# A change to a kernel

A Trainium2 kernel in Tile. Each change is traced through the code before it is run; then its result is given, and at the end why.

## The inputs

From the reference program:

~~~python
kernel_name = 'mk_cond_resid_d2_seqx_r8_66e575'
~~~

The reference program's inputs, by name, type and shape:

~~~text
x: float32 [8, 128, 512]
itok_B_0_15: int32 [8]
itok_Bx16_0_63: int32 [8, 16]
itok_B_207_1644: int32 [8]
L0_cond_weight: float32 [16, 512, 512]
L1_cond_Wq: float32 [4096, 512]
L1_cond_Wk: float32 [1024, 512]
L1_cond_Wv: float32 [1024, 512]
L1_cond_Wo: float32 [512, 4096]
L1_cond_q_norm_w: float32 [128]
L1_cond_k_norm_w: float32 [128]
L1_cond_k_cache: float32 [64, 32, 8, 128]
L1_cond_v_cache: float32 [64, 32, 8, 128]
~~~

## The kernel

This version passes the check below.

~~~python
import math
from contextlib import ExitStack
import numpy as np
import concourse.bass as bass
import concourse.tile as tile
from concourse import mybir
from concourse.masks import make_identity
from concourse._compat import with_exitstack
FP = mybir.dt.float32
I32 = mybir.dt.int32
AF = mybir.ActivationFunctionType
ALU = mybir.AluOpType
AX = mybir.AxisListType
PSUM = bass.MemoryType.PSUM
P = 128
B = 8
S = 128
HID = 512
KC = HID // P
D = 128
HQ, HK = 32, 8
REP = HQ // HK
PAGES, PSIZE, NPP = 64, 32, 16
L = NPP * PSIZE
LC = L // P
LA = L + S
Q4 = P // 4
NC = LA // P
QK = LA // 4
NADAPT = 16
G = 4
GK = HK // G
GQ = HQ // G
THETA = 10000.0
EPS = 1e-6
SCALE = 1.0 / float(np.sqrt(D))
FAR = 1e30
TWO_PI_1 = 6.28125
TWO_PI_2 = math.floor((2 * math.pi - TWO_PI_1) * 2**20) / 2**20
TWO_PI_3 = 2 * math.pi - TWO_PI_1 - TWO_PI_2
ROUND = 1.5 * 2**23
PI_BELOW = 3.1415925
@with_exitstack
def lora_then_paged_attention(
    ctx: ExitStack,
    tc: tile.TileContext,
    x: bass.AP,
    adapter_ids: bass.AP,
    block_table: bass.AP,
    seqlens: bass.AP,
    lora_w: bass.AP,
    wq: bass.AP,
    wk: bass.AP,
    wv: bass.AP,
    wo: bass.AP,
    q_norm_w: bass.AP,
    k_norm_w: bass.AP,
    k_cache: bass.AP,
    v_cache: bass.AP,
    inv_freq: bass.AP,
    out: bass.AP,
):
    nc = tc.nc
    H2 = D // 2
    GW = GK * D
    def pool(name, bufs=1, **kw):
        return ctx.enter_context(tc.tile_pool(name=name, bufs=bufs, **kw))
    const = pool("const")
    wts = pool("wts")
    stage = pool("stage", 3)
    facing = pool("facing", 2)
    lora = pool("lora")
    cache = pool("cache")
    values_p = pool("values", 2)
    news = pool("news", 3)
    work = pool("work")
    probs = pool("probs", 3)
    turned = pool("turned", 2)
    pts = pool("pts")
    small = pool("small", 2)
    xch = pool("xch", 3, space=bass.MemoryType.DRAM)
    ps_sc = pool("ps_sc", 2, space=PSUM)
    ps_mm = pool("ps_mm", 4, space=PSUM)
    ctx.enter_context(tc.manual_schedule())
    acc = [const.tile([P, HID], FP, name=f"acc_{b}") for b in range(B)]
    x1T = [const.tile([P, KC, S], FP, name=f"x1T_{b}") for b in range(B)]
    def load_x(b, eng=None):
        (eng or nc.sync).dma_start(out=acc[b], in_=x[b])
    load_x(0, nc.scalar)
    t = work.tile([P, 4, 4, Q4], FP, tag="tq1", name="row_f")
    row_f = t.rearrange("p a h q -> p (a h q)")[0:1, :]
    t = work.tile([P, 4, S], I32, tag="oT0", name="row_i")
    row_i = t.rearrange("p a s -> p (a s)")[0:1, :]
    NB = 4 * B * LC
    at_len, at_ivf, at_bt, at_ids, at_wn = 0, B, B + H2, B + H2 + NB, B + H2 + NB + B
    parts = (slice(0, at_bt), slice(at_bt, at_wn + 2 * D))
    def load_row(eng, to, lo, src):
        eng.dma_start(out=to[:, lo : lo + src.shape[-1]], in_=src)
    load_row(nc.scalar, row_f, at_ivf, inv_freq.unsqueeze(0))
    load_row(nc.scalar, row_i, at_len, seqlens.unsqueeze(0))
    def weight_rows(kind, g, n, m=1):
        if kind == "kv":
            src = wk if n < 2 else wv
            lo = g * GW + (n % 2) * P
            return src[lo : lo + m * P, :]
        if kind in ("q0", "q1"):
            lo = (g * GQ + 4 * int(kind[1])) * D + n * P
            return wq[lo : lo + m * P, :]
        half = int(kind[1])
        lo = (g * GQ + 4 * half) * D
        return wo[n * P : (n + m) * P, lo : lo + 4 * D]
    raw = {}
    first = {}
    for kind, pl, tag in (("kv", turned, "tp"), ("lora", turned, "tp"), ("q0", pts, "pT")):
        t = pl.tile([P, 4, REP, QK], FP, tag=tag, name=f"raw_{kind}")
        first[kind] = t.rearrange("p a r k -> p (a r k)")[:, 0 : 4 * HID]
    t = wts.tile([P, 4, 4, 4, Q4], FP, tag="o1", name="raw_q1")
    first["q1"] = t.rearrange("p n b c j -> p (n b c j)")
    def load_first(kind, n, m, eng):
        eng.dma_start(
            out=first[kind][:, n * 512 : (n + m) * 512].rearrange("p (n i) -> p n i", n=m),
            in_=weight_rows(kind, 0, n, m).rearrange("(n p) i -> p n i", p=P),
        )
        for k in range(n, n + m):
            raw[kind, 0, k] = first[kind][:, k * 512 : (k + 1) * 512]
    lraw = {}
    def load_lora(b, dst, parts=1):
        n = nc.values_load(
            adapter_ids.unsqueeze(0)[:, b : b + 1],
            engines=[mybir.EngineType.SP],
            min_val=0,
            max_val=NADAPT - 1,
            skip_runtime_bounds_check_because="an adapter's number is below the number of adapters",
        )
        lraw[b] = dst
        for k in range(parts):
            js = slice(4 * k // parts, 4 * (k + 1) // parts)
            nc.sync.dma_start(
                out=dst.rearrange("p (j i) -> p j i", j=4)[:, js, :],
                in_=lora_w[bass.ds(n, 1), :, :].rearrange("m (p j) i -> p (m j) i", j=4)[:, js, :],
            )
    def lora_tile(b):
        t = lora.tile([P, 4, REP, QK], FP, tag="raw", name=f"lraw_{b}")
        return t.rearrange("p a r k -> p (a r k)")[:, 0 : 4 * HID]
    load_first("kv", 0, 2, nc.sync)
    load_first("kv", 2, 2, nc.scalar)
    load_lora(0, first["lora"], 2)
    load_first("q0", 0, 4, nc.sync)
    for n in (0, 2):
        load_first("q1", n, 2, nc.sync)
    load_x(1)
    load_lora(1, lora_tile(1))
    load_x(2)
    for k in range(2):
        for n in range(4):
            t = (acc, x1T)[k][B - 4 + n]
            raw[f"o{k}", 0, n] = t if k == 0 else t.rearrange("p c s -> p (c s)")
            nc.sync.dma_start(out=raw[f"o{k}", 0, n], in_=weight_rows(f"o{k}", 0, n))
    pages = work.tile([P, 4, S], FP, tag="oT1", name="pages").rearrange("p h d -> p (h d)")
    ones = pages[0:1, 2 * NB : 2 * NB + P]
    nc.gpsimd.memset(ones, 1.0)
    ident = const.tile([P, P], FP, name="ident")
    make_identity(nc, ident)
    load_row(nc.gpsimd, row_i, at_bt, block_table.rearrange("b n -> (b n)").unsqueeze(0))
    load_row(nc.gpsimd, row_i, at_ids, adapter_ids.unsqueeze(0))
    load_row(nc.gpsimd, row_f, at_wn, k_norm_w.unsqueeze(0))
    load_row(nc.gpsimd, row_f, at_wn + D, q_norm_w.unsqueeze(0))
    wn = const.tile([P, 2, D], FP, name="wn")
    par = const.tile([P, 1], I32, name="par")
    nc.gpsimd.iota(par, pattern=[[0, 1]], base=0, channel_multiplier=1)
    inner = const.tile([P, 1], FP, name="inner")
    quad = const.tile([P, 1], FP, name="quad")
    for a in range(4):
        rows = slice(Q4 * a, Q4 * a + Q4)
        nc.gpsimd.iota(
            inner[rows, :],
            pattern=[[0, 1]],
            base=0,
            channel_multiplier=1,
            allow_small_or_imprecise_dtypes=True,
        )
        nc.gpsimd.memset(quad[rows, :], float(a))
    key_no = const.tile([P, 4, LC, Q4], FP, name="key_no")
    nc.gpsimd.iota(
        key_no,
        pattern=[[1, 4], [P, LC], [4, Q4]],
        base=0,
        channel_multiplier=0,
        allow_small_or_imprecise_dtypes=True,
    )
    mhalf = const.tile([P, GQ + GK], FP, name="mhalf")
    nc.gpsimd.memset(mhalf, -0.5)
    mask = const.tile([P, 4, NC, Q4], FP, name="mask")
    nc.gpsimd.memset(mask[:, :, LC, :], 0.0)
    lora_ix = const.tile([P, B], I32, name="lora_ix")
    lora_rows = lora_w.rearrange("m (p j) i -> (m p) (j i)", j=4)
    def gather_lora(b):
        lraw[b] = lora_tile(b)
        nc.gpsimd.indirect_dma_start(
            out=lraw[b],
            out_offset=None,
            in_=lora_rows,
            in_offset=bass.IndirectOffsetOnAxis(ap=lora_ix[:, b : b + 1], axis=0),
        )
    steps = [(g, b) for g in range(G) for b in range(B)]
    last = len(steps) - 1
    by_pe = {(0, 0), (0, 1), (1, 0), (last, 0), (last, 1)}
    TR = 0.11
    turns_at = {}
    def at(i, s, early, f, n=4):
        turns_at.setdefault((i + s // 8, s % 8), []).append((early, n * TR, f))
    for i, (g, b) in enumerate(steps):
        if i == 0:
            at(i, 2, False, lambda: turn_q(0, 1))
            at(i, 7, False, lambda: turn_q(1, 0))
            for n, h in enumerate((7, 8, 9, 10)):
                at(i, h, False, lambda n=n: turn_weights(("o1", 0, n)))
        if i == last:
            at(i - 1, 6, False, lambda: turn_q(last, 0))
            at(i, 2, True, lambda: turn_q(last, 1))
        for j, n, slot in ((0, i - 1, 6), (1, i, 2)):
            if (i, 0) in by_pe and i:
                at(n, slot, bool(j), lambda i=i, j=j: turn_k(i, j), 1)
            elif i:
                at(n, slot + 1 - j, True, lambda i=i, j=j: copy_k(i, j), 0)
            elif j:
                at(n, slot, True, lambda: turn_k(0, 1), 1)
        if g == 0 and b + 2 < B:
            at(i, 0, True, lambda b=b: turn_x(b + 2))
            for c in range(KC):
                at(i, c if i else c + 2, False, lambda b=b, c=c: turn_lora(b + 2, c))
            at(i, 8 if i else 9, True, lambda b=b: turn_x1(b + 2))
    for turns in turns_at.values():
        turns.sort(key=lambda t: not t[0])
    turns_of, turn_when, reads_at = [], {}, {}
    def read_at(slot, key):
        reads_at.setdefault(slot, []).append(key)
    for g in range(1, G):
        before = 8 * B * (g - 1)
        for k, kind in enumerate(("kv", "q0", "q1")):
            for n in range(4):
                turn_when[before + 9 + 5 * (4 * k + n) // 2] = len(turns_of)
                turns_of.append((kind, g, n))
                read_at(before + 8 * (B - 2) + (2, 4, 6)[k] + n, (kind, g, n))
        for n, slot in enumerate((39, 42, 45, 62, 64, 66, 68, 70)):
            key = (f"o{n // 4}", g, n % 4)
            turn_when[before + slot] = len(turns_of)
            turns_of.append(key)
            read_at(8 * (B * g + 1) + n - n // 4 * 3, key)
    loaded = [0]
    def load_next(eng=nc.scalar):
        if loaded[0] < len(turns_of):
            key = turns_of[loaded[0]]
            loaded[0] += 1
            t = stage.tile([P, 512], FP, tag="st", name="st_{}_{}_{}".format(*key))
            eng.dma_start(out=t, in_=weight_rows(*key))
            raw[key] = t
    val_ix = const.tile([P, G, B * LC], I32, name="val_ix")
    key_ix = const.tile([P, G, B * LC], I32, name="key_ix")
    rows_of = {}
    def row_parts():
        sel = const.tile([P, 3], FP, name="sel")
        for k in range(3):
            nc.vector.tensor_scalar(sel[:, k : k + 1], inner, 8.0 * (k + 1), None, ALU.is_ge)
        sk = const.tile([P, 1], FP, name="sk")
        nc.vector.scalar_tensor_tensor(
            out=sk, in0=inner, scalar=4.0, in1=quad, op0=ALU.mult, op1=ALU.add
        )
        for k in range(3):
            nc.vector.scalar_tensor_tensor(
                out=sk, in0=sel[:, k : k + 1], scalar=-32.0, in1=sk, op0=ALU.mult, op1=ALU.add
            )
        nc.vector.tensor_scalar(sk, sk, float(G), None, ALU.mult)
        sv = const.tile([P, 1], FP, name="sv")
        nc.vector.tensor_scalar(sv, inner, float(G), None, ALU.mult)
        temp = pages
        bt_f = temp[:, 0 : 4 * B * LC].rearrange("p (c q) -> p c q", q=4)
        rows_of.update(sel=sel, sk=sk, sv=sv, bt_f=bt_f)
        for k, name in enumerate(("key", "step", "val")):
            rows_of[name] = temp[:, (4 + k) * B * LC : (5 + k) * B * LC]
    def row_numbers():
        sel, sk, bt_f = (rows_of[n] for n in ("sel", "sk", "bt_f"))
        key, step = (rows_of[n] for n in ("key", "step"))
        for k in range(3):
            nc.gpsimd.tensor_tensor(step, bt_f[:, :, k + 1], bt_f[:, :, k], ALU.subtract)
            nc.gpsimd.tensor_scalar(step, step, sel[:, k : k + 1], 1.0, ALU.mult, ALU.mult)
            nc.gpsimd.tensor_tensor(key, key if k else bt_f[:, :, 0], step, ALU.add)
        nc.gpsimd.tensor_scalar(key, key, float(PSIZE * G), sk, ALU.mult, ALU.add)
        first_table(key_ix, "key")
    def row_values():
        sv, bt_f, val = (rows_of[n] for n in ("sv", "bt_f", "val"))
        for r in range(4):
            rows = slice(32 * r, 32 * r + 32)
            nc.gpsimd.tensor_scalar(
                val[rows, :], bt_f[rows, :, r], float(PSIZE * G), sv[rows, :], ALU.mult, ALU.add
            )
        first_table(val_ix, "val")
    def row_tables(groups):
        for g in groups:
            nc.vector.tensor_scalar(key_ix[:, g, :], rows_of["key"], float(g), None, ALU.add)
            nc.vector.tensor_scalar(val_ix[:, g, :], rows_of["val"], float(g), None, ALU.add)
    def first_table(ix, name):
        nc.gpsimd.tensor_scalar(ix[:, 0, :], rows_of[name], 0.0, 1.0, ALU.add, ALU.mult)
    CW = const.tile([P, 2, B, D], FP, name="CW")
    SW = const.tile([P, 2, B, D], FP, name="SW")
    len_f = const.tile([P, B], FP, name="len_f")
    rope = {}
    def table_set(func):
        nc.scalar.activation(rope["one"], rope["one"], func)
    rope["one"] = const.tile([P, 1], FP, name="one")
    nc.gpsimd.memset(rope["one"], 0.0)
    def spread(k):
        t = ps_mm.tile([P, HID], FP, tag="mm", name=f"spread_{k}")
        n = parts[k].stop - parts[k].start
        nc.tensor.matmul(t[:, 0:n], lhsT=ones, rhs=row_f[:, parts[k]], start=True, stop=True)
        return t
    def rope_angles():
        nc.vector.tensor_copy(row_f[:, 0:B], row_i[:, 0:B])
        row = spread(0)
        nc.vector.tensor_copy(len_f, row[:, 0:B])
        par_f = rope["par"] = const.tile([P, 1], FP, name="par_f")
        nc.vector.tensor_copy(par_f, par)
        pos = const.tile([P, B], FP, name="pos")
        nc.vector.tensor_scalar(pos, len_f, par_f, None, ALU.add)
        def temp(tag):
            n = 4 + GK if tag in ("q0", "tq0") else 4
            t = work.tile([P, n, D], FP, tag=tag, name=f"rope_{tag}")
            return t[:, 0:4, :].rearrange("p h (u d) -> p (h u) d", u=2)
        ang, turns, sin, cos = temp("q0"), temp("q1"), temp("tq0"), temp("sw")
        nc.vector.tensor_tensor(
            ang,
            pos.unsqueeze(2).to_broadcast([P, B, H2]),
            row[:, at_ivf : at_ivf + H2].unsqueeze(1).to_broadcast([P, B, H2]),
            ALU.mult,
        )
        nc.vector.tensor_scalar(turns, ang, 1.0 / (2 * math.pi), ROUND, ALU.mult, ALU.add)
        nc.vector.tensor_scalar(turns, turns, ROUND, None, ALU.subtract)
        for part in (TWO_PI_1, TWO_PI_2, TWO_PI_3):
            nc.vector.scalar_tensor_tensor(
                out=ang, in0=turns, scalar=-part, in1=ang, op0=ALU.mult, op1=ALU.add
            )
        nc.vector.tensor_scalar(ang, ang, PI_BELOW, -PI_BELOW, ALU.min, ALU.max)
        rope.update(ang=ang, sin=sin, cos=cos)
    def row_rest():
        nc.vector.tensor_copy(row_f[:, at_bt:at_wn], row_i[:, at_bt:at_wn])
        row = spread(1)
        nc.vector.tensor_copy(rows_of["bt_f"].rearrange("p c q -> p (c q)"), row[:, 0:NB])
        nc.vector.scalar_tensor_tensor(
            out=lora_ix,
            in0=row[:, NB : NB + B],
            scalar=float(HID // 4),
            in1=rope["par"].to_broadcast([P, B]),
            op0=ALU.mult,
            op1=ALU.add,
        )
        for n in range(2):
            lo = at_wn - at_bt + (1 - n) * D
            nc.scalar.copy(wn[:, n, :], row[:, lo : lo + D])
    def rope_sin():
        ang, sin, cos = rope["ang"], rope["sin"], rope["cos"]
        nc.scalar.activation(sin, ang, AF.Sin)
        nc.scalar.activation(cos, ang, AF.Abs)
    def rope_cos():
        cos = rope["cos"]
        nc.vector.tensor_scalar(cos, cos, -1.0, math.pi / 2, ALU.mult, ALU.add)
        nc.scalar.activation(cos, cos, AF.Sin)
        table_set(AF.Exp)
    def rope_table(n):
        sin, cos = rope["sin"], rope["cos"]
        if n == 0:
            nc.vector.tensor_scalar(wn[:, 0, :], wn[:, 0, :], -SCALE, None, ALU.mult)
        w1 = wn[:, n, 0:H2].unsqueeze(1).to_broadcast([P, B, H2])
        w2 = wn[:, n, H2:D].unsqueeze(1).to_broadcast([P, B, H2])
        nc.vector.tensor_tensor(SW[:, n, :, H2:D], sin, w1, ALU.mult)
        nc.vector.scalar_tensor_tensor(
            out=SW[:, n, :, 0:H2], in0=sin, scalar=-1.0, in1=w2, op0=ALU.mult, op1=ALU.mult
        )
        nc.vector.tensor_tensor(CW[:, n, :, 0:H2], cos, w1, ALU.mult)
        nc.vector.tensor_tensor(CW[:, n, :, H2:D], cos, w2, ALU.mult)
    pending, later, to_write = [], [], []
    UNIT = 0.86
    def transposed(name, blocks, dsts, copy=None, spare=False):
        if spare:
            t = ps_sc.tile([P, 1024], FP, tag="sc", name=name)[:, 0:HID]
        else:
            t = ps_mm.tile([P, HID], FP, tag="mm", name=name)
        t = t.rearrange("p (c n) -> p c n", c=4)
        for j, blk in enumerate(blocks):
            nc.tensor.transpose(t[:, j, :], blk, ident)
        for dst, lo, n in dsts:
            (copy or nc.scalar.copy)(dst, t[:, lo : lo + n, :])
    def chunks(ap):
        return [ap[:, c * P : (c + 1) * P] for c in range(KC)]
    wT = {}
    def turn_weights(key, copy=nc.scalar.copy):
        kind, a, n = key
        if kind not in wT:
            wT[kind] = wts.tile([P, 4, 4, 4, Q4], FP, tag=kind, name=f"w_{kind}_{a}")
        t = ps_mm.tile([P, HID], FP, tag="mm", name="wt_{}_{}_{}".format(*key))
        rows = raw.pop(key)
        for c in range(KC):
            nc.tensor.transpose(t[:, c * P : (c + 1) * P], rows[:, c * P : (c + 1) * P], ident)
        copy(
            wT[kind][:, n, :, :, :].rearrange("p b c j -> p c b j"),
            t.rearrange("p (c b j) -> p c b j", c=4, b=4),
        )
    def weights_of(kind, c):
        return wT[kind].rearrange("p n b c j -> p (n b) c j")[:, :, c, :]
    w_dram = {}
    def send_weights(kind, a, n):
        t = facing.tile([P, 4, 4, Q4], FP, tag="tw", name=f"tw_{kind}_{a}_{n}")
        nc.vector.transpose(t, raw.pop((kind, a, n)).rearrange("p (c i a) -> p a c i", c=4, a=4))
        if n == 0:
            w_dram[kind, a] = xch.tile([4, 4, P, 4 * Q4], FP, tag=f"xw_{kind}", name=f"xw_{kind}_{a}")
        return lambda: nc.scalar.dma_start(
            out=w_dram[kind, a][n].rearrange("b (i a) x -> (b i) (a x)", a=4),
            in_=t.rearrange("p a c j -> p (a c j)"),
        )
    def receive_weights(kind, a, n):
        if n == 0:
            wT[kind] = wts.tile([P, 4, 4, 4, Q4], FP, tag=kind, name=f"w_{kind}_{a}")
        nc.scalar.dma_start(
            out=wT[kind][:, n, :, :, :].rearrange("p b c j -> p b (c j)"),
            in_=w_dram[kind, a][n].rearrange("b p x -> p b x"),
        )
    def turn_lora(b, c, copy=None, spare=False):
        if c == 0:
            wT["lora"] = lora.tile([P, KC, 4, P], FP, tag="wT", name=f"wT_{b}")
        rows = lraw[b].rearrange("p (j i) -> p j i", j=4)
        transposed(
            f"lw_{b}_{c}",
            [rows[:, j, c * P : (c + 1) * P] for j in range(4)],
            [(wT["lora"][:, c, :, :], 0, 4)],
            copy,
            spare,
        )
    def turn_lora_row(b, j, copy):
        if j == 0:
            wT["lora"] = lora.tile([P, KC, 4, P], FP, tag="wT", name=f"wT_{b}")
        rows = lraw[b].rearrange("p (j i) -> p j i", j=4)
        transposed(f"lw_{b}_{j}", chunks(rows[:, j, :]), [(wT["lora"][:, :, j, :], 0, 4)], copy)
    def turn_x(b, copy=None):
        transposed(f"x_{b}", chunks(acc[b]), [(x1T[b], 0, 4)], copy)
    def turn_x1(b, copy=None):
        transposed(f"x1_{b}", chunks(acc[b]), [(x1T[b], 0, 4)], copy)
    def group(name, pieces, after, width=HID):
        y = [None]
        def piece(k, operands):
            if k == 0:
                if len(pending) > 1:
                    run(pending)
                y[0] = ps_mm.tile([P, HID], FP, tag="mm", name=name)[:, 0:width]
            lhsT, rhs = operands()
            nc.tensor.matmul(y[0], lhsT=lhsT, rhs=rhs, start=(k == 0), stop=(k == len(pieces) - 1))
            if k == len(pieces) - 1:
                after(y[0])
        return [(UNIT, lambda k=k, o=o: piece(k, o)) for k, o in enumerate(pieces)]
    def add_to_acc(b, store=False, half=None):
        cols = slice(0, HID) if half is None else slice(256 * half, 256 * half + 256)
        def after(y):
            def add():
                nc.vector.tensor_tensor(acc[b][:, cols], y, acc[b][:, cols], ALU.add)
                if store:
                    (nc.scalar if half else nc.sync).dma_start(
                        out=out[b][:, cols], in_=acc[b][:, cols]
                    )
            pending.append(add)
        return after
    def lora_y(b):
        def after(y):
            def add():
                a = acc[b].rearrange("s (p j) -> s j p", j=4)
                nc.vector.tensor_tensor(a, y.rearrange("s (j p) -> s j p", j=4), a, ALU.add)
            pending.append(add)
        return group(
            f"y_{b}",
            [
                lambda c=c: (x1T[b][:, c, :], wT["lora"][:, c, :, :].rearrange("k j p -> k (j p)"))
                for c in range(KC)
            ],
            after,
        )
    k_rows = k_cache.rearrange("n s (g h) d -> (n s g) (h d)", g=G)
    v_rows = v_cache.rearrange("n s (g h) d -> (n s g) (h d)", g=G)
    class Step:
        def __init__(self):
            self.kT, self.qT, self.q, self.pT, self.oT = {}, {}, {}, {}, {}
            self.scaled = set()
    st = [Step() for _ in steps]
    def gather(i, dst, src, rows, c):
        g, b = steps[i]
        at = b * LC + c
        nc.gpsimd.indirect_dma_start(
            out=dst[:, c, :],
            out_offset=None,
            in_=src,
            in_offset=bass.IndirectOffsetOnAxis(ap=rows[:, g, at : at + 1], axis=0),
        )
    def gather_k(i, c):
        s = st[i]
        if c == 0:
            s.kc = cache.tile([P, LC, GW], FP, tag="kc", name=f"kc_{i}")
        gather(i, s.kc, k_rows, key_ix, c)
    def gather_v(i, c):
        s = st[i]
        if c == 0:
            s.vc = values_p.tile([P, LC, GW], FP, tag="vc", name=f"vc_{i}")
        gather(i, s.vc, v_rows, val_ix, c)
    def make_mask(i):
        b = steps[i][1]
        nc.vector.tensor_scalar(
            mask[:, :, 0:LC, :], key_no, len_f[:, b : b + 1], FAR, ALU.is_ge, ALU.mult
        )
    def rotate(i, y, dst, ss, table, n, between=None):
        b = steps[i][1]
        heads = GK if table else 4
        t = y[:, 0 : heads * D].rearrange("p (h d) -> p h d", d=D)
        sq = work.tile([P, D], FP, tag="sq", name=f"sq_{i}_{table}")
        for h in range(heads):
            nc.scalar.activation(
                sq, t[:, h, :], AF.Square, scale=float(D) ** -0.5, accum_out=ss[:, h : h + 1]
            )
        sw = work.tile([P, 4, D], FP, tag="sw", name=f"sw_{i}_{table}")
        turned_order = i > 0 and (i, n) in by_pe
        cw = dst
        if turned_order and table:
            cw = sw[:, 2 : 2 + heads, :]
        elif turned_order:
            cw = work.tile([P, 4 if n else 4 + GK, D], FP, tag=f"tq{n}", name=f"cw_{i}_{n}")
            cw = cw[:, 0:4, :]
        nc.vector.tensor_tensor(
            cw, t, CW[:, table, b, :].unsqueeze(1).to_broadcast([P, heads, D]), ALU.mult
        )
        for lo, hi in ((0, H2), (H2, 0)):
            nc.vector.tensor_tensor(
                sw[:, 0:heads, lo : lo + H2],
                t[:, :, hi : hi + H2],
                SW[:, table, b, lo : lo + H2].unsqueeze(1).to_broadcast([P, heads, H2]),
                ALU.mult,
            )
        if between:
            between()
        if turned_order:
            nc.gpsimd.tensor_tensor(
                dst.rearrange("p h (i a) -> p h a i", a=4),
                cw.rearrange("p h (a i) -> p h a i", a=4),
                sw[:, 0:heads, :].rearrange("p h (a i) -> p h a i", a=4),
                ALU.add,
            )
        else:
            add = nc.gpsimd if i or table else nc.vector
            add.tensor_tensor(dst, cw, sw[:, 0:heads, :], ALU.add)
    def norm_scales(i, n, width):
        s = st[i]
        ss = s.ss[n]
        rs = small.tile([P, 6], FP, tag=f"rs{n}", name=f"rs_{i}_{n}")
        nc.gpsimd.tensor_scalar(ss[:, 0:width], ss[:, 0:width], EPS, 1.0, ALU.add, ALU.mult)
        nc.gpsimd.tensor_tensor(rs[:, 0:width], ss[:, 0:width], mhalf[:, 0:width], ALU.pow)
        def rest():
            for h in range(4):
                q = s.q[n][:, h, :]
                nc.scalar.activation(q, q, AF.Identity, scale=rs[:, h : h + 1])
            if n == 0:
                for j in range(GK):
                    nc.vector.tensor_scalar(
                        s.k[:, j, :], s.k[:, j, :], rs[:, 4 + j : 5 + j], None, ALU.mult
                    )
            s.scaled.add(n)
            if (i, n) not in by_pe:
                later.append(lambda: send_q(i, n))
        pending.append(rest)
    def project(i, what):
        g, b = steps[i]
        s = st[i]
        def after_kv(y):
            s.q[0] = work.tile([P, 4 + GK, D], FP, tag="q0", name=f"q_{i}_0")
            s.k = s.q[0][:, 4 : 4 + GK, :]
            s.vn = news.tile([P, GW], FP, tag="vn", name=f"vn_{i}")
            s.ss = [
                small.tile([P, 6], FP, tag=f"ss{n}", name=f"ss_{i}_{n}") for n in range(2)
            ]
            def rest():
                nc.scalar.copy(s.vn, y[:, GW : 2 * GW])
                rotate(i, y, s.k, s.ss[0][:, 4:6], 1, 0)
            pending.append(rest)
        def after_q(n):
            def after(y):
                if n:
                    s.q[n] = work.tile([P, 4, D], FP, tag=f"q{n}", name=f"q_{i}_{n}")
                def rest():
                    rotate(
                        i,
                        y,
                        s.q[n][:, 0:4, :],
                        s.ss[n][:, 0:4],
                        0,
                        n,
                        lambda: norm_scales(i, n, 6 if n == 0 else 4),
                    )
                pending.append(rest)
            return after
        after = after_kv if what == "kv" else after_q(int(what[1]))
        return group(
            f"pj_{i}_{what}",
            [lambda c=c: (x1T[b][:, c, :], weights_of(what, c)) for c in range(KC)],
            after,
        )
    def turn_kc(i, j, copy=None):
        s = st[i]
        s.kT[j] = work.tile([P, 4, NC, Q4], FP, tag=f"kT{j}", name=f"kT_{i}_{j}")
        t = ps_mm.tile([P, HID], FP, tag="mm", name=f"kct_{i}_{j}")
        t = t.rearrange("d (c a i) -> d c a i", c=LC, a=4)
        for c in range(LC):
            nc.tensor.transpose(
                t[:, c, :, :].rearrange("d a i -> d (a i)"), s.kc[:, c, j * D : (j + 1) * D], ident
            )
        (copy or nc.scalar.copy)(s.kT[j][:, :, 0:LC, :].rearrange("d a c i -> d c a i"), t)
    def turn_k(i, j, copy=None):
        s = st[i]
        t = ps_mm.tile([P, HID], FP, tag="mm", name=f"kt_{i}_{j}")
        t = t[:, 0:P].rearrange("d (i a) -> d i a", a=4)
        nc.tensor.transpose(t.rearrange("d i a -> d (i a)"), s.k[:, j, :], ident)
        (copy or nc.scalar.copy)(s.kT[j][:, :, LC, :].rearrange("d a i -> d i a"), t)
    def copy_k(i, j):
        s = st[i]
        nc.scalar.copy(
            s.kT[j][:, :, LC, :].rearrange("d a (b i) -> d a b i", b=4),
            s.qT[0][:, :, 4 + j, :].rearrange("d b (i a) -> d a b i", a=4),
        )
    def qT_tile(i, n):
        heads = 4 if n else 4 + GK
        return work.tile([P, 4, heads, Q4], FP, tag=f"qT{n}", name=f"qT_{i}_{n}")
    def turn_q(i, n, copy=None):
        s = st[i]
        assert n in s.scaled
        s.qT[n] = qT_tile(i, n)
        t = ps_mm.tile([P, HID], FP, tag="mm", name=f"qt_{i}_{n}")
        for h in range(4):
            nc.tensor.transpose(t[:, h * S : (h + 1) * S], s.q[n][:, h, :], ident)
        (copy or nc.scalar.copy)(
            s.qT[n][:, :, 0:4, :].rearrange("d b h q -> d h b q"), t.rearrange("d (h b q) -> d h b q", h=4, b=4)
        )
    to_read = []
    def exchange(dst, src):
        for b in range(4):
            nc.sync.dma_start(
                out=dst[:, b, :].unsqueeze(1), in_=src[Q4 * b : Q4 * b + Q4, :, :]
            )
    def send_k(i):
        s = st[i]
        tk = s.tk = work.tile([P, 4, GK, LC * Q4], FP, tag="tk", name=f"tk_{i}")
        for j in range(GK):
            nc.vector.transpose(
                tk[:, :, j, :].rearrange("p a (c k) -> p a c k", c=LC),
                s.kc[:, :, j * D : (j + 1) * D].rearrange("p c (a d) -> p a c d", a=4),
            )
    def move_k(i, j):
        s = st[i]
        s.kT[j] = work.tile([P, 4, NC, Q4], FP, tag=f"kT{j}", name=f"kT_{i}_{j}")
        exchange(s.kT[j][:, :, 0:LC, :].rearrange("d b c k -> d b (c k)"), s.tk[:, :, j, :])
    def send_q(i, n):
        s = st[i]
        heads = 4 if n else 4 + GK
        tq = work.tile([P, 4, heads, Q4], FP, tag=f"tq{n}", name=f"tq_{i}_{n}")
        nc.vector.transpose(tq, s.q[n].rearrange("p h (a d) -> p a h d", a=4))
        def move():
            s.qT[n] = qT_tile(i, n)
            exchange(
                s.qT[n].rearrange("d b h q -> d b (h q)"), tq.rearrange("p a h q -> p a (h q)")
            )
        to_read.append((now[0], 0, move))
    now = [0]
    def values(i, j, at_once=False):
        s = st[i]
        def operands(c):
            pT = s.pT[j].rearrange("p b r (c q) -> p c (b r) q", c=NC)
            v = s.vc[:, c, :] if c < LC else s.vn
            return v[:, j * D : (j + 1) * D], pT[:, c, :, :]
        def after(o):
            s.oT[j] = work.tile([P, REP, S], FP, tag=f"oT{j}", name=f"oT_{i}_{j}")
            def copy():
                nc.scalar.copy(s.oT[j].rearrange("p h s -> p (h s)"), o)
            if at_once:
                copy()
            else:
                pending.append(copy)
        return group(f"o_{i}_{j}", [lambda c=c: operands(c) for c in range(NC)], after)
    def output(i, half=None):
        g, b = steps[i]
        s = st[i]
        cols = slice(0, 16) if half is None else slice(8 * half, 8 * half + 8)
        return group(
            f"out_{i}",
            [
                lambda h=h: (s.oT[h // 4][:, h % 4, :], weights_of(f"o{h // 4}", h % 4)[:, cols, :])
                for h in range(GQ)
            ],
            add_to_acc(b, g == G - 1, half),
            HID if half is None else HID // 2,
        )
    class Unit:
        pass
    def turn_p(u, r):
        if r == 0:
            u.tp = turned.tile([P, 4, REP, QK], FP, tag="tp", name=f"tp_{u.i}_{u.j}")
        nc.vector.transpose(u.tp[:, :, r, :], u.p.pop(r).rearrange("q (a k) -> q a k", a=4))
    def turn_p_pe(u, r):
        if r == 0:
            u.pT = turned.tile([P, 4, REP, QK], FP, tag="tp", name=f"pT_{u.i}_{u.j}")
            st[u.i].pT[u.j] = u.pT
        t = ps_sc.tile([P, 1024], FP, tag="sc", name=f"pt_{u.i}_{r}")
        p = u.p.pop(r)
        for c in range(NC):
            nc.tensor.transpose(t[:, c * P : (c + 1) * P], p[:, c * P : (c + 1) * P], ident)
        nc.scalar.copy(
            u.pT[:, :, r, :].rearrange("p b (c q) -> p c b q", c=NC),
            t[:, 0:LA].rearrange("p (c b q) -> p c b q", c=NC, b=4),
        )
    def move(u):
        pl, tag = (lora, "raw") if u.j and u.i >= B - 3 else (pts, "pT")
        pT = pl.tile([P, 4, REP, QK], FP, tag=tag, name=f"pT_{u.i}_{u.j}")
        exchange(pT.rearrange("p b r k -> p b (r k)"), u.tp.rearrange("p a r k -> p a (r k)"))
        st[u.i].pT[u.j] = pT
    def run(queue):
        calls = list(queue)
        queue.clear()
        for f in calls:
            f()
    both = [0]
    def either(dst, src):
        both[0] += 1
        if both[0] % 2:
            nc.scalar.copy(dst, src)
        else:
            nc.vector.tensor_copy(dst, src)
    def flush(pieces=()):
        for _, f in pieces:
            f()
        while pending:
            run(pending)
    on_act, on_vec = nc.scalar.copy, nc.vector.tensor_copy
    row_parts()
    table_set(AF.Sin)
    rope_angles()
    turn_x(0, on_act)
    for n in (2, 3, 0, 1):
        turn_weights(("kv", 0, n), on_act)
    rope_sin()
    row_rest()
    for j in range(4):
        turn_lora_row(0, j, (on_act, on_vec)[j % 2])
    row_numbers()
    for c in range(LC):
        gather_k(0, c)
    row_values()
    rope_cos()
    for _, f in lora_y(0):
        f()
    rope_table(1)
    for n in range(2):
        turn_weights(("q0", 0, n), on_act)
    flush()
    for n in range(2, 4):
        turn_weights(("q0", 0, n), on_act)
    turn_x1(0, on_vec)
    for n in range(2):
        turn_weights(("q1", 0, n), on_act)
    make_mask(0)
    for _, f in project(0, "kv"):
        f()
    rope_table(0)
    run(pending)
    for _, f in project(0, "q0"):
        f()
    run(pending)
    for j in range(GK):
        turn_kc(0, j, on_vec)
    for n in range(2, 4):
        turn_weights(("q1", 0, n), on_act)
    run(pending)
    for c in range(LC):
        gather_k(1, c)
    row_tables(range(1, G))
    for _, f in project(0, "q1"):
        f()
    turn_x(1, on_vec)
    for c in range(KC):
        turn_lora(1, c, on_vec if c % 2 else on_act, True)
    gather_lora(2)
    turn_q(0, 0, on_act)
    turn_k(0, 0, on_act)
    for _ in range(3):
        load_next()
    prev = None
    for i, (g, b) in enumerate(steps):
        s = st[i]
        main = []
        if i == 0:
            main += lora_y(1)
            def second(n):
                run(pending)
                if n == 2:
                    turn_x1(1)
                turn_weights(("o0", 0, n))
            main += [(4 * TR * (1 + n // 2), lambda n=n: second(n)) for n in range(3)]
            main += [(4 * TR, lambda: turn_weights(("o0", 0, 3)))]
        early = i >= B - 2
        if i and not early:
            main += values(i - 1, 0)
        if i < last:
            main += project(i + 1, "kv") + project(i + 1, "q0")
        if early:
            main += values(i - 1, 0)
        if i == last:
            main += output(i - 2)
        if g == 0 and b + 2 < B and i:
            main += lora_y(b + 2)
        if i and not early:
            main += values(i - 1, 1)
        if i < last:
            main += project(i + 1, "q1")
        if early and i < last:
            main += values(i - 1, 1)
        if i == 0:
            main += lora_y(2)
        if i == last:
            pieces = output(i - 1)
            main += pieces[:3] + values(i - 1, 1, True) + pieces[3:]
        elif i and i != last - 1:
            main += output(i - 1)
        unit = None
        for h in range(8):
            j, r = h // 4, h % 4
            if r == 0:
                unit = Unit()
                unit.i, unit.j, unit.p = i, j, {}
                unit.mn, unit.sm, unit.rc = (
                    small.tile([P, REP], FP, tag=t, name=f"{t}_{i}_{j}") for t in ("mn", "sm", "rc")
                )
            sc = ps_sc.tile([P, 1024], FP, tag="sc", name=f"sc_{i}_{h}")
            for lo, hi in ((0, L), (L, LA)):
                nc.tensor.matmul(
                    sc[:, lo:hi],
                    lhsT=s.qT[j][:, r, 0:4, :].rearrange("d h q -> d (h q)"),
                    rhs=s.kT[j].rearrange("d a c i -> d (a c i)")[:, lo:hi],
                    start=True,
                    stop=True,
                )
            p = probs.tile([P, LA], FP, tag="p", name=f"p_{i}_{h}")
            unit.p[r] = p
            one = slice(r, r + 1)
            nc.vector.tensor_tensor_reduce(
                out=p,
                in0=sc[:, 0:LA],
                in1=mask.rearrange("p a c i -> p (a c i)"),
                scale=1.0,
                scalar=3.0e38,
                op0=ALU.add,
                op1=ALU.min,
                accum_out=unit.mn[:, one],
            )
            now[0] = 8 * i + h
            run(pending)
            turns = turns_at.pop((i, h), [])
            for early, _, f in turns:
                if early:
                    f()
            nc.scalar.activation(
                p, p, AF.Exp, bias=unit.mn[:, one], scale=-1.0, accum_out=unit.sm[:, one]
            )
            if prev is not None:
                u, pr = prev
                if u.i < last or u.j == 0:
                    turn_p(u, pr)
                if pr == REP - 1:
                    to_read.append((8 * i + h, 1, lambda u=u: move(u)))
            run(later)
            run(to_write)
            if 8 * i + h in turn_when:
                to_write.append(send_weights(*turns_of[turn_when[8 * i + h]]))
            for key in reads_at.get(8 * i + h, []):
                receive_weights(*key)
            due = [r for r in to_read if r[0] < 8 * i + h]
            to_read[:] = [r for r in to_read if r[0] == 8 * i + h]
            for _, _, f in sorted(due, key=lambda r: r[1]):
                f()
            if h == 0 and i:
                move_k(i, 1)
            if h == (2 if i else 3) and i < last:
                send_k(i + 1)
            if h == 4 and i < last:
                move_k(i + 1, 0)
            ahead = sum(c for k in range(h + 1, 8) for _, c, _ in turns_at.get((i, k), []))
            mine = sum(t[1] for t in turns)
            share = (sum(c for c, _ in main) + ahead + mine) / (8 - h) - mine
            took = 0.0
            while main and (h == 7 or took + main[0][0] / 2 <= share):
                cost, f = main.pop(0)
                f()
                took += cost
            for early, _, f in turns:
                if not early:
                    f()
            if i == last and h > 4:
                turn_p_pe(*prev)
            nc.vector.reciprocal(unit.rc[:, one], unit.sm[:, one])
            q = p
            if i == last and j == 1:
                unit.p[r] = probs.tile([P, LA], FP, tag="p", name=f"pk_{h}")
                p = p.rearrange("q (a c i) -> q a c i", a=4, c=NC)
                q = unit.p[r].rearrange("q (c i a) -> q a c i", a=4, c=NC)
            nc.gpsimd.tensor_scalar(q, p, unit.rc[:, one], 1.0, ALU.mult, ALU.mult)
            prev = (unit, r)
            if i < last:
                if i + 1 < last and h in ((3, 5) if i else (4, 5)):
                    c = 0 if h < 5 else 2
                    gather_k(i + 2, c)
                    gather_k(i + 2, c + 1)
                if i == 0 and h in (1, 2):
                    gather_v(0, 2 * h - 2)
                    gather_v(0, 2 * h - 1)
                for c in {6: (0, 1), 7: (2, 3)}.get(h, ()) if i else (range(LC) if h == 7 else ()):
                    gather_v(i + 1, c)
                if h == 6:
                    pending.append(lambda i=i: make_mask(i + 1))
            if g == 0 and h == 6 and b + 3 < B:
                load_x(b + 3)
                gather_lora(b + 3)
            if 8 * i + h - 1 in turn_when:
                load_next()
    run(pending)
    halves = [output(last, half) for half in range(2)]
    both = halves[0][0:4] + halves[1][0:4]
    for part in (values(last, 0), both, values(last, 1), halves[0][4:], halves[1][4:]):
        for _, f in part:
            f()
        run(pending)
        if prev is not None:
            turn_p_pe(*prev)
            prev = None
_INS = [
    "x",
    "itok_B_0_15",
    "itok_Bx16_0_63",
    "itok_B_207_1644",
    "L0_cond_weight",
    "L1_cond_Wq",
    "L1_cond_Wk",
    "L1_cond_Wv",
    "L1_cond_Wo",
    "L1_cond_q_norm_w",
    "L1_cond_k_norm_w",
    "L1_cond_k_cache",
    "L1_cond_v_cache",
]
_OUT = ((B, S, HID), "float32")
def _inv_freq():
    e = np.arange(0, D, 2, dtype=np.float32) / np.float32(D)
    power = np.power(THETA, e.astype(np.float64)).astype(np.float32)
    return np.float32(1.0) / power
def kernel(**inputs):
    import concourse.bacc as bacc
    from concourse.bass_utils import run_bass_kernel_spmd
    nc = bacc.Bacc("TRN2", target_bir_lowering=False, num_devices=1)
    arrays = {f"in_{name}_dram": np.ascontiguousarray(inputs[name]) for name in _INS}
    arrays["in_inv_freq_dram"] = _inv_freq()
    args = [
        nc.dram_tensor(name, a.shape, mybir.dt.from_np(a.dtype), kind="ExternalInput").ap()
        for name, a in arrays.items()
    ]
    shape, dtype = _OUT
    args.append(
        nc.dram_tensor("out_0_dram", shape, mybir.dt.from_np(np.dtype(dtype)), kind="ExternalOutput").ap()
    )
    with tile.TileContext(nc) as tc:
        lora_then_paged_attention(tc, *args)
    r = run_bass_kernel_spmd(nc, [arrays], core_ids=[0])
    return r.results[0]["out_0_dram"]
~~~

## The check

Each version is built for the chip and then run in the instruction-level simulator with its race detector on. The run must end, and the outputs must be finite and agree with the reference within bounds. A version can fail by a data race, a semaphore race, a deadlock, NaN or inf, wrong values, a read of memory that it has not written, or a refusal by the build. The simulator fills memory that was never written with NaN and refuses most reads of bytes that still belong to an earlier tile. Tile gives a tile its slot at its first write; tiles of one tag take their slots in the order in which the code first writes them, while other ready work may be reordered; a deadlock over slots is found when the kernel is built. The race detector takes semaphore waits and drains, with what follows from them, as order. Queue order serves between TensorE's matmuls and transposes, except in the row-tile case below; on another engine it does not order a compute instruction's write after an earlier compute instruction's read, whatever the distance. It also counts as data races, when nothing orders them, two engines on one PSUM bank and 32-partition quadrant, reads included; two matmuls from different row tiles of one tiling mode into one bank and quadrant; and two Pool instructions in which different Q7 cores both read or both write the same 16 partitions, the cores being counted from each operand's start partition. A wait on an engine's compute instruction covers its earlier compute instructions. Most reads of SBUF or PSUM bytes last written under another tensor's name are refused, padding included.

## Change 1, to the kernel above

~~~diff
--- before.py
+++ after.py
@@ -804,7 +804,7 @@
                 turn_weights(("o0", 0, n))
             main += [(4 * TR * (1 + n // 2), lambda n=n: second(n)) for n in range(3)]
             main += [(4 * TR, lambda: turn_weights(("o0", 0, 3)))]
-        early = i >= B - 2
+        early = i >= B - 1
         if i and not early:
             main += values(i - 1, 0)
         if i < last:
@@ -813,10 +813,10 @@
             main += values(i - 1, 0)
         if i == last:
             main += output(i - 2)
+        if i and not early:
+            main += values(i - 1, 1)
         if g == 0 and b + 2 < B and i:
             main += lora_y(b + 2)
-        if i and not early:
-            main += values(i - 1, 1)
         if i < last:
             main += project(i + 1, "q1")
         if early and i < last:
~~~

### Trace

1. Hunks in order.
- Hunk 1: `early = i >= B - 1` moves the threshold from 6 to 7. Only step i = 6 (g = 0, b = 6) changes class.
- Hunk 2: the non-early `values(i - 1, 1)` now stands before `lora_y(b + 2)`. Both are present only for i = 1..5.
- Touched, among others: order in `main`; tags "raw" (pool `lora`, 1 slot), "pT" (1 slot), "mm" (4), "oT0"/"oT1"; the dict `st[i].pT`. No shapes, operands or pool sizes change.

2. When is pT[j] created? At (i, h), `prev` is the previous head. With `pr == REP - 1`, `to_read.append((8 * i + h, 1, lambda u=u: move(u)))` runs. It is due one slot later through `r[0] < 8 * i + h`. Unit (i-1, 0) is queued at (i-1, 4) and moved at (i-1, 5). Unit (i-1, 1) is queued at (i, 0) and moved at (i, 1), before that slot's `while main` loop. So `values(i - 1, 1)` cannot start at h = 0 without a KeyError.

3. Which tag? `pl, tag = (lora, "raw") if u.j and u.i >= B - 3 else (pts, "pT")`. For u.i = 0..4 both halves share the single "pT" slot, so every piece of `values(i - 1, 0)` must be traced before `move` at (i, 1). For u.i ≥ 5 the j = 1 half uses "raw".

4. Pacing for i = 1..5. The list is values0 (5 pieces), kv (4), q0 (4), values1 (5), lora_y (4), q1 (4), output (8): 34 × 0.86 = 29.24. Turns: h0 has turn_x 0.44, turn_lora 0.44 and, from i = 2, turn_x1 0.44. h1..3 have 0.44 each, and copy_k costs 0.
- i = 2..5, h0: share = (29.24 + 1.32 + 1.32)/8 − 1.32 = 2.67. A piece is taken while took + 0.43 ≤ share, so 3 pieces.
- Only 3 of the 5 values0 pieces are then traced before `move` at h = 1, which disagrees with step 3.

5. Correction to step 3. `move` allocates a new tile under the same tag, and the remaining values0 pieces still name `s.pT[0]`. The new tile's `exchange` DMAs on `nc.sync` wait for the slot until those matmuls finish. The matmuls read only vc, vn and the old pT. This prefix (values0, kv, q0, 13 pieces) and the total cost are untouched for i = 1..5, so its trace positions are identical to before.

6. Where does values1 now land for i = 2..5? The running counts are: h1 share (26.66+1.32)/7 − 0.44 = 3.56, 4 pieces (7); h2 (23.22+0.88)/6 − 0.44 = 3.58, 4 (11); h3 (19.78+0.44)/5 − 0.44 = 3.60, 4 (15); then h4 4 (19), h5 4 (23). Piece 14 falls at h3, after the move at h1, so `s.pT[1]` exists. For i = 1 the total is the same and piece 14 also falls well past h1.

7. lora_y is now pieces 19–22, at h4–h5, previously 14–17. Its weights come from `turn_lora(b + 2, c)` at h = 0..3, which is earlier. Its add goes to `pending` at h5 and runs at h6. `turn_x1(b + 2)` sits at slot 8, the next step's h0, after `run(pending)`, so it reads the updated acc. `gather_lora(b + 3)` at h6 needs "raw", whose readers are the turn_lora transposes of h0..3.

8. PSUM "mm": `piece` with k == 0 does `if len(pending) > 1: run(pending)`, and every head runs pending. At most about two finished groups plus one open group hold slots. turn_lora at h3 falls inside the open values1 group and takes another slot, evacuated immediately. Four slots suffice, and each tile is its own bank.

9. oT1: the values1 copy now comes earlier. The previous oT1 tile's readers, `output(i - 2)`, were traced in step i-1. `output(i - 1)` reads `s.oT[1]` from piece 31, after the copy.

10. Step i = 6, now non-early: values(5,0), kv, q0, values(5,1), q1, output(5), 30 pieces, 25.8. The one turn is `turn_x1(7)` at (6, 0), early, 0.44. h0 share = 26.24/8 − 0.44 = 2.84, so 3 pieces, all values(5,0). Does project(7, "kv") read x1T[7] before x1 is written? `turn_x1(7)` is traced at h0 ahead of the main loop. lora_y(7) ends at (5, 5), and its add runs at (5, 6). The order holds.
- pT(5,0) was moved at (5, 5). pT(5,1) takes "raw" at (6, 1), after lraw_7's readers at (5, 0..3). values(5,1) begins at piece 14, near h3–h4.
- q0 becomes pieces 10–13. h1 takes 4 (share 3.32, total 7), h2 3 (3.30 gives 4: total 11), h3 reaches 15. The rotate, norm_scales and send_q chain follows through h4–h6, before qT(7,0) is read at (7, 0). copy_k(7,0) at (6, 7) needs `s.qT[0]`: rotate h4, scaling h5 (or sooner), send_q h5, move h6. It exists in time, matching the i = 2..5 timing.
- Weight receives for kv g = 1 at slots 50–53: project(7,"kv") at pieces 6–9 finishes at h2, slot 50. The new "kv" tile is allocated at slot 50, before the main loop, and `wT[kind]` is reassigned there. `weights_of` is evaluated lazily in each piece. Pieces 8–9 run at h2, after `receive_weights(("kv", 1, 0))`, and read the new tile, with only n = 0 traced and n = 1..3 unwritten.

11. Pieces 6–7 read the old tile and were traced earlier, so the slot frees without a cycle. Piece 8 reads all 16 (n b) blocks of the new tile, whose n = 1..3 bytes still belong to the old tile. The forecast is a refused read of another tile's data, certain on every schedule.

Verdict before the run: it reads memory that it has not written, or goes out of bounds (chance of passing: 4 in 100).

### Result

The version read memory that it had not written, or went out of bounds.

~~~text
RuntimeError: Attempt to read data for sbuf tensor w_kv_1_2429 (id: 384) accessed memory that's potentially conflicting with
  - w_kv_0_230 (line 398, id: 54)
~~~

## Trying a fix

Steps 10 and 11 found it: `w_kv_1_2429` (id 384) is the new tile read by pieces 8–9, and `w_kv_0_230` (line 398, id 54) owns the bytes not yet received. The first kv receive must follow piece 9, hence one slot later.

~~~diff
--- before.py
+++ after.py
@@ -242,5 +242,5 @@
                 turn_when[before + 9 + 5 * (4 * k + n) // 2] = len(turns_of)
                 turns_of.append((kind, g, n))
-                read_at(before + 8 * (B - 2) + (2, 4, 6)[k] + n, (kind, g, n))
+                read_at(before + 8 * (B - 2) + (3, 4, 6)[k] + n, (kind, g, n))
         for n, slot in enumerate((39, 42, 45, 62, 64, 66, 68, 70)):
             key = (f"o{n // 4}", g, n % 4)
~~~

Step 6 reaches 3, 7, 11, 15, 19 and 23 pieces after h0 to h5. Thus kv ends at h2 before slot 51, q0 at h3 before 52, and q1 at h5 before 54. The kv receives end at slot 54, before project(8, "kv") starts at 56; later groups keep the same gap. The remaining risk is a hidden wait cycle in the reordered pieces, but each new receive waits only on matmuls traced earlier. Chance of passing: 91 in 100.

The patched version passed the check.

The run confirms that one slot closes the fault; it was not run on a chip. The patch cures it and keeps both hunks, giving up one slot between the kv receives and their first use in all three later groups. q0 and q1 needed no shift. "waits only on matmuls traced earlier" is false: each receive also waits for its send's DMA into `w_dram`, likewise traced earlier.

## Why change 1 failed

The rule comes from the code: `receive_weights` at n = 0 rebinds `wT[kind]`, and `weights_of` looks the tile up when a piece is traced, so the last piece of a projection has to be traced before that rebinding. The refusal is the check's rule.

Before the change, step 6 was early: kv was pieces 1–4, finished at slot 49.

A chip would be harmed too (not run): block n = 0 holds group 1's `wk` rows, so step 7, in group 0, would get wrong keys for its first KV head.

The trace in hindsight. The last bullet of step 10 decided it, and step 11 drew the right consequence.

- Step 3: "must be traced before `move` at (i, 1)" is false. For i = 2..5 only 3 of the 5 pieces are, as steps 4 and 5 found.
- Step 4: "h1..3 have 0.44 each" is false for i = 1. There h0, h1 and h2 each also carry a `turn_weights(("o1", 0, n))`, h1 carries `turn_x1(2)` and h2 carries `turn_k(1, 1)`, so the turns of h0..3 cost 1.32, 1.32, 0.99 and 0.44. Piece 14 still falls at h3.
- Step 6: "h4 4 (19), h5 4 (23)" is false. The shares are 16.34/4 = 4.09 and 12.04/3 = 4.01, which take 5 pieces each, for totals 20 and 25. `lora_y` still spans h4–h5.
- Step 9: "The previous oT1 tile's readers, `output(i - 2)`" is false for i = 1. There the previous tile of that tag is `pages`, whose last readers, in `row_tables`, were traced before the loop, so the order still holds.
- Step 10: "h2 3" is false. That slot takes 4 pieces, total 11, as its own bracket says. "The one turn" is false too: `copy_k(6, 1)` at h2 and `copy_k(7, 0)` at h7 are turns of cost 0, so the shares stand.

Steps 5 and 8 rested on Tile's slot handling. The patched version keeps that order of pieces and built without a slot deadlock, which bears both out.

To carry over. When a change reorders pieces in a paced queue whose operands are looked up at trace time, recount the slot at which each weight-reading piece lands and compare it with the slot at which that name is rebound to the next group's tile.
